# A change to a kernel

A Trainium2 kernel in raw Bass. Each change is traced through the code before it is run; then its result is given, and at the end why.

## The inputs

From the reference program:

~~~python
kernel_name = 'mk_lm_tower_d1_tok_ids512_r4_9efc51'
~~~

The reference program's inputs, by name, type and shape:

~~~text
x: int32 [32, 128]
itok_BS_0_21: int32 [32, 128]
L0_tok_W_embed: float32 [22, 128]
L0_tok_W_proj: float32 [128, 128]
L0_tok_b_proj: float32 [128]
L0_tok_W_gap: float32 [256]
L0_tok_b_gap: float32 [1]
L0_attn_Wq: float32 [8, 16]
L0_attn_Wk: float32 [8, 16]
L0_attn_Wv: float32 [8, 16, 16]
L0_attn_Wm: float32 [128, 128]
L0_ffn_Wg: float32 [128, 8]
L0_ffn_W: float32 [8, 128, 512]
L0_ffn_V: float32 [8, 128, 512]
L0_ffn_W2: float32 [8, 512, 128]
~~~

## The kernel

This version passes the check below. Parts that the changes do not touch are left out, as marked.

~~~python
import concourse.bass as bass
from concourse import mybir
from contextlib import ExitStack
def tower(nc, tok_x, tok_y, we_t, w_proj, b_proj, w_gap, b_gap, iota66, wqk_pl, wv_bd, w_m, w_g, w_up, v_up, w_down,
          eye, below, head_mask, row_consts, rank8, region0, out):
    f32 = mybir.dt.float32
    i32 = mybir.dt.int32
    ALU = mybir.AluOpType
    ACT = mybir.ActivationFunctionType
    AX = mybir.AxisListType
    NB, T, E = 32, 128, 128
    NV = we_t.shape[1]
# ... lines 13 to 29 left out
    with ctx:
        def sb(name, shape, dt=f32):
            return ctx.enter_context(nc.sbuf_tensor(name, shape, dt))
        def pb(name, shape, dt=f32):
            return ctx.enter_context(nc.psum_tensor(name, shape, dt))
        def sem(name):
            return ctx.enter_context(nc.semaphore(name))
# ... lines 37 to 68 left out
        h1 = thf
# ... lines 70 to 95 left out
            at += size
            parts.append(part.rearrange("p (a b c) -> p a b c", b=shape[1], c=shape[2]) if len(shape) == 3
                         else part.rearrange("p (a c) -> p a c", c=shape[1]))
        U, V, M, X, TH, N, C3 = parts
        free = D[:, at - (RING + 3 * ROWS) * H:at]
        tokx = TH[0:V3, SKEW:SKEW + NB * T // H, :].rearrange("p a c -> p (a c)").bitcast(i32)
        toky = free[0:NV, 0:NB * T].bitcast(i32)
        gy = free[0:V3, 0:NB * T // 2].bitcast(bf16)
        ohx, ohy = (free[0:n, NB * T * k // 2:NB * T * (k + 1) // 2].bitcast(bf16) for k, n in ((2, V3), (3, NV)))
        ye = al("ye", [128, H + 2], i32)
        te = al("te", [128, H + 2])
        yz = al("yz", [128, 1], i32)
        tz = al("tz", [128, 1])
        xz = al("xz", [128, 1])
        lz = al("lz", [128, 1])
        mz = al("mz", [128, 1])
        raw_v = al("raw_v", [E, E])
        raw_m = al("raw_m", [E, E])
        raw_below = al("raw_below", [128, 128])
        tokid = al("tokid", [128, NB, 2], i32)
        bgap2 = al("bgap2", [128, 1])
        zt = al("zt", [E, NV])
        gm = al("gm", [NV, NV])
        gpart = al("gpart", [NV, 3, NV], bf16)
        gleft = al("gleft", [NV, 2, NV])
        uv = al("uv", [NV, 2])
        cnt = al("cnt", [NV, 2, 4, NB])
        thr = al("thr", [T, NB, T])
        align.close()
        wup_hi, wup_lo, vup_hi, vup_lo = (
            sb(n, [128, NX, F], fr) for n in ("wup_hi", "wup_lo", "vup_hi", "vup_lo"))
        wdn = sb("wdn", [128, NX, FC, E])
        def parts_of(c):
            kind, e = c // NX, c % NX
            staged = stage[c % 2][:]
            hi, lo = ((wup_hi, wup_lo), (vup_hi, vup_lo))[kind]
            return hi[:, e, :], lo[:, e, :], staged
        h0q = [sb(f"h0q{k}", [T, 4, T]) for k in range(2)]
        gb = sb("gb", [T, 4, T])
        xf = sb("xf", [T, 4, T])
        xb = sb("xb", [T, 4, T])
        stage = [sb(f"stage{k}", [128, F]) for k in range(2)]
        x1 = [sb(f"x1{k}", [T, 4, T]) for k in range(2)]
        xn = [sb(f"xn{k}", [T, 4, T]) for k in range(2)]
        xnt = [sb(f"xnt{k}", [128, 512]) for k in range(2)]
        rden = sb("rden", [128, T])
        heads_sb = sb("heads_sb", [128, 4, T])
        ybuf = sb("ybuf", [T, 4, T])
        ont = [sb(f"ont{k}", [128, 5 * T]) for k in range(2)]
        x3t = sb("x3t", [128, 512])
        sq = [sb(f"sq{k}", [128, 1024]) for k in range(3)]
        pt = [sb(f"pt{k}", [128, 1024]) for k in range(2)]
        qk_hi = sb("qk_hi", [128, 128], fr)
        qk_x = sb("qk_x", [128, 128])
        qk_k = sb("qk_k", [128, 128])
        qs = [sb(f"qs{k}", [128, 128], fr) for k in range(2)]
        kx = [sb(f"kx{k}", [128, 1024], fr) for k in range(2)]
        va = [sb(f"va{k}", [128, 4, NH, 2 * HD]) for k in range(2)]
        pay = [sb(f"pay{k}", [128, 4, 2, ROW]) for k in range(3)]
        st6 = sb("st6", [128, 4, 6])
        mv = sb("mv", [128, 2, 4, 2])
        r1 = sb("r1", [128, 2, 2, 4])
# ... lines 158 to 164 stand in the diff
        ohk = sb("ohk", [128, 2, 4, NX])
        msk = sb("msk", [128, 5, NX], bf16)
        top = sb("top", [128, 2, 4])
        first = sb("first", [128, 4])
        gate = sb("gate", [128, 2, 4])
        rank = sb("rank", [128, 4, NX])
        slotf = sb("slotf", [128, 2, 4])
        slot = sb("slot", [128, NQ, 2, 4], i32)
        tilesf = sb("tilesf", [128, TILES])
        tilf = sb("tilf", [128, 2, TILES])
        past = sb("past", [128, TILES, NX])
        ones8 = sb("ones8", [128, NX])
        xrow = [stage[k // 2][:, ROW * (k % 2):ROW * (k % 2) + ROW] for k in range(4)]
        yrow = [ybuf[:, k, :] for k in range(4)]
        xcol_hi = [sb(f"xcol_hi{k}", [128, T], fr)[:, :] for k in range(2)]
        xcol_lo = [sb(f"xcol_lo{k}", [128, T], fr)[:, :] for k in range(2)]
        act_up = [sq[0][:, F * k:F * k + F] for k in range(2)]
        hid = [sq[1][:, F * k:F * k + F] for k in range(2)]
        hidt = xnt
        dest = sb("dest", [128, 4], i32)
        rowgate = sb("rowgate", [128, 4])
        ya = [sq[q // 2][:, 512 * (q % 2):512 * (q % 2) + 512].rearrange("p (b j) -> p b j", j=T)
              for q in range(NQ - 2)] + [t[:, :, :] for t in x1]
        yb = [t.rearrange("p (b j) -> p b j", j=T) if len(t.shape) == 2 else t for t in
              [pt[0][:, 0:512], pt[0][:, 512:1024], pt[1][:, 0:512], pt[1][:, 512:1024],
               h0q[0][:, :, :], h0q[1][:, :, :], gb[:, :, :], xf[:, :, :]]]
        s_in = sem("s_in")
        s_tok = sem("s_tok")
        s_oh = sem("s_oh")
        s_cnt = sem("s_cnt")
        s_small = sem("s_small")
        s_smallv = sem("s_smallv")
        s_gyp = sem("s_gyp")
        s_gy = sem("s_gy")
        s_thp = sem("s_thp")
        s_thf = sem("s_thf")
        s_thr = sem("s_thr")
        s_th = [sem(f"s_th{c}") for c in range(BLKS)]
        s_gap = sem("s_gap")
        s_edge = sem("s_edge")
        s_init = sem("s_init")
        s_above = sem("s_above")
        s_row = sem("s_row")
        s_weigh = sem("s_weigh")
        s_add = sem("s_add")
        s_lin = sem("s_lin")
        s_diff = sem("s_diff")
        s_coef = sem("s_coef")
        s_ren = sem("s_ren")
        s_lst = [sem(f"s_lst{c}") for c in range(BLKS)]
        s_zm = sem("s_zm")
        s_zl = sem("s_zl")
        s_zd = sem("s_zd")
        s_zp = sem("s_zp")
        s_e2 = sem("s_e2")
        s_out = sem("s_out")
        s_ohy = sem("s_ohy")
        s_tokx = sem("s_tokx")
        s_thw = [sem(f"s_thw{c}") for c in range(BLKS)]
        s_qkh = sem("s_qkh")
        s_stage = [sem(f"s_stage{k}") for k in range(2)]
        s_whi = sem("s_whi")
        s_wlo = sem("s_wlo")
        s_wd = sem("s_wd")
        s_wraw = sem("s_wraw")
        s_sent = sem("s_sent")
        s_rkc = sem("s_rkc")
        s_xcl = sem("s_xcl")
        s_const = sem("s_const")
        s_consts = sem("s_consts")
        s_ldq = [sem(f"s_ldq{q}") for q in range(NQ)]
        s_half = sem("s_half")
        s_h0 = sem("s_h0")
        s_ldx = [sem(f"s_ldx{q}") for q in range(NQ)]
        s_dv = sem("s_dv")
        s_xn = sem("s_xn")
# ... lines 241 to 246 stand in the diff
        s_va = sem("s_va")
        s_qkp = sem("s_qkp")
        s_qk = sem("s_qk")
        s_d = sem("s_d")
        s_sq = sem("s_sq")
        s_mn = sem("s_mn")
        s_p = sem("s_p")
        s_ptp = sem("s_ptp")
        s_pta = sem("s_pta")
        s_ptd = sem("s_ptd")
        s_o = sem("s_o")
        s_num = sem("s_num")
        s_rden = sem("s_rden")
        s_bc = sem("s_bc")
        s_on = sem("s_on")
        s_rp = sem("s_rp")
        s_h1 = sem("s_h1")
        s_x3 = sem("s_x3")
        s_x3c = sem("s_x3c")
        s_x3tp = sem("s_x3tp")
        s_x3t = sem("s_x3t")
        s_lgp = sem("s_lgp")
        s_df = sem("s_df")
        s_ex = sem("s_ex")
        s_msk = sem("s_msk")
        s_rkp = sem("s_rkp")
        s_slot = sem("s_slot")
        s_pay = sem("s_pay")
        s_pad0 = sem("s_pad0")
        s_table = sem("s_table")
        s_counts = sem("s_counts")
        s_padw = sem("s_padw")
        s_xr = [sem(f"s_xr{k}") for k in range(4)]
        s_xc = sem("s_xc")
        s_xcp = sem("s_xcp")
        s_up = sem("s_up")
        s_silu = sem("s_silu")
        s_hid = sem("s_hid")
        s_htp = sem("s_htp")
        s_ht = sem("s_ht")
        s_dn = sem("s_dn")
        s_y = sem("s_y")
        s_dest = sem("s_dest")
        s_ys = [sem(f"s_ys{k}") for k in range(4)]
        s_yl = [sem(f"s_yl{q}") for q in range(NQ)]
        s_fin = sem("s_fin")
        s_sc = [sem(f"s_sc{k}") for k in range(8)]
        block = ctx.enter_context(nc.Block())
        def need(eng, s, n):
            if n > 0:
                eng.wait_ge(s, n)
        def shifted(t, row, rows, second):
            a = t[:, row:row + rows, 0:H]
            return bass.AP(tensor=a.tensor, offset=a.offset, ap=[a.ap[0], [H + 1, rows], [1, second], [1, H]])
        def cells(t, s, lo, hi):
            return t[:, s, lo:hi]
        def span(c, h):
            lo, hi = max(c * ROWS, SKEW * h), min((c + 1) * ROWS, T + SKEW * h)
            return lo, hi
        def lane_rows(t, d, h, lo, hi):
            lo, hi = lo - SKEW * h, hi - SKEW * h
# ... lines 308 to 336 left out
        def pair(piece, n, ahead):
            if 0 <= n + ahead < NB:
                piece(n + ahead)
        def quad(piece, n, ahead):
            if (n + ahead) % 4 == 0 and 0 <= n + ahead < NB:
                piece((n + ahead) // 4)
        def late(piece, n, ahead, by):
            q = (n + ahead) // 4
            if (n + ahead) % 4 == 0 and 0 <= q < NQ - 3:
                piece(q)
            q = (n + ahead + by) // 4
            if (n + ahead + by) % 4 == 0 and NQ - 3 <= q < NQ:
                piece(q)
        def pta(n):
            return n + (n + 1) // 2
        def ptd(n):
            return n // 2
        def at_tile(k):
            return slice(k, k + 1) if isinstance(k, int) else bass.ds(k, 1)
        def round_of(k, c):
            return 16 * (k // 4 + 1) if isinstance(k, int) else (k - c) * 4 + 16
        CHUNKS = 2 * NX
        stored = [128] * (BLKS - 1) + [192]
        @block.sync
        def _(sp):
            sp.dma_start(toky[:], tok_y.partition_broadcast(NV)).then_inc(s_tok, 16)
            sp.dma_start(tokx[:], tok_x.partition_broadcast(V3)).then_inc(s_tokx, 16)
            sp.wait_ge(s_thf, NQ)
            sp.wait_ge(s_thr, NQ)
            for c in range(BLKS):
                lo, hi = c * ROWS, min((c + 1) * ROWS, T)
                sp.dma_start(th_dram[0][:, lo:hi, :].rearrange("b i j -> i b j"), thf[lo:hi, :, :]).then_inc(s_thw[c], 16)
                sp.dma_start(th_dram[1][:, T - hi:T - lo, :].rearrange("b i j -> i b j"),
                             thr[T - hi:T - lo, :, :]).then_inc(s_thw[c], 16)
                sp.wait_ge(s_thw[c], 32)
                sp.wait_ge(s_cnt, 2)
                for h in range(2):
                    lo, hi = span(c, h)
                    for d in range(2):
                        lane = 64 * h + 32 * d
                        sp.dma_start(TH[lane:lane + 32, lo:hi, :],
                                     lane_rows(th_dram, d, h, lo, hi)).then_inc(s_th[c], 16)
            def store_rows(c, first, end):
                for h in range(2):
                    lo, hi = span(c, h)
                    lo, hi = max(lo, c * ROWS + first), min(hi, c * ROWS + end)
                    if lo >= hi:
                        continue
                    at = slot_of(c, lo - c * ROWS + 1)
                    for d in range(2):
                        lanes = slice(64 * h + 32 * d, 64 * h + 32 * d + 32)
                        gauge = M[lanes, at:at + hi - lo, 1:H + 1] if d else N[lanes, lo % RING:lo % RING + hi - lo, :]
                        sp.dma_start(lane_rows(g_dram, d, h, lo, hi), gauge).then_inc(s_lst[c], 16)
                        sp.dma_start(lane_rows(x_dram, d, h, lo, hi),
                                     X[lanes, at:at + hi - lo, 1:H + 1]).then_inc(s_lst[c], 16)
            for c in range(BLKS - 1):
                sp.wait_ge(s_lin, ROWS * (c + 1))
                store_rows(c, 0, ROWS)
            sp.wait_ge(s_lin, STEPS - SKEW)
            store_rows(BLKS - 1, 0, ROWS - SKEW)
            sp.wait_ge(s_lin, STEPS)
            store_rows(BLKS - 1, ROWS - SKEW, ROWS)
# ... lines 399 to 404 stand in the diff
                sp.dma_start(h0q[q % 2][:], g_dram[0, b].rearrange("b i j -> i b j")).then_inc(s_ldq[q], 16)
                sp.dma_start(gb[:], g_dram[1, b].rearrange("b i j -> i b j")).then_inc(s_ldq[q], 16)
            def load_linear(q):
                need(sp, s_h0, q)
                b = slice(4 * q, 4 * q + 4)
                sp.dma_start(xf[:], x_dram[0, b].rearrange("b i j -> i b j")).then_inc(s_ldx[q], 16)
                sp.dma_start(xb[:], x_dram[1, b].rearrange("b i j -> i b j")).then_inc(s_ldx[q], 16)
            def load_weights(c):
                kind, e = c // NX, c % NX
                need(sp, s_whi, c - 1)
                need(sp, s_wlo, c - 1)
                sp.dma_start(stage[c % 2][:], (w_up, v_up)[kind][e]).then_inc(s_stage[c % 2], 16)
            def load_down(e):
                sp.dma_start(wdn[:, e, :, :], w_down[e].rearrange("(c p) n -> p c n", p=128)).then_inc(s_wd, 16)
            for n in STEPS_OF_ATTENTION:
                quad(load_linear, n, 14)
                quad(load_gauge, n, 17)
                if 0 <= n + 3 < CHUNKS:
                    load_weights(n + 3)
                if CHUNKS <= n < CHUNKS + NX:
                    load_down(n - CHUNKS)
            sp.wait_ge(s_pad0, 2)
            sp.dma_start(xd_dram[NX * REG:NX * REG + 128, :], padt[:]).then_inc(s_padw, 16)
            sp.wait_ge(s_whi, CHUNKS)
            sp.wait_ge(s_wlo, CHUNKS)
            def pad(e):
                sp.wait_ge(s_counts, 1)
                row = sp.value_load(tili[0:1, 2, e:e + 1], min_val=0, max_val=NX * REG)
                sp.dma_start(xd_dram[bass.ds(row, 128), :], padt[:]).then_inc(s_padw, 16)
            def rows_sent(quads, tables):
                for k in range(8):
                    sp.wait_ge(s_sc[k], 16 * quads)
                sp.wait_ge(s_table, tables)
            def load(k, c):
                row = sp.value_load(tili[0:1, 0, bass.ds(k, 1)] if not isinstance(k, int) else tili[0:1, 0, k:k + 1],
                                    min_val=0, max_val=NX * REG)
                if not (isinstance(k, int) and k < 4):
                    sp.wait_ge(s_xcp, k - 3)
                    sp.wait_ge(s_dest, k - 3)
                sp.dma_start(xrow[c], xd_dram[bass.ds(row, 128), :]).then_inc(s_xr[c], 16)
            rows_sent(HALF // 4, 1)
            for k in range(UNROLLED):
                if k == EARLY:
                    rows_sent(NQ, 2)
                    sp.wait_ge(s_padw, 16 * (NX + 1))
                load(k, k % 4)
                if 0 <= k - PADS_AT < NX:
                    pad(k - PADS_AT)
            with sp.Fori(UNROLLED, ROUNDS_END, 4) as t:
                for c in range(4):
                    load(t + c, c)
            for k in range(ROUNDS_END, TILES):
                load(k, k % 4)
            for c in range(4):
                sp.wait_ge(s_ys[c], 16 * len(range(c, TILES, 4)))
            for q in range(NQ):
                b = slice(4 * q, 4 * q + 4)
                y = y_dram.rearrange("(k b t) e -> k t b e", k=2, t=T)
                sp.dma_start(ya[q], y[0][:, b, :]).then_inc(s_yl[q], 16)
                sp.dma_start(yb[q], y[1][:, b, :]).then_inc(s_yl[q], 16)
            for q in range(NQ):
                b = slice(4 * q, 4 * q + 4)
                sp.wait_ge(s_fin, 2 * q + 2)
                sp.dma_start(out[b].rearrange("b i j -> i b j"), h1[:, b, :]).then_inc(s_out, 16)
            sp.wait_ge(s_out, 16 * NQ)
        @block.tensor
        def _(pe):
# ... lines 472 to 506 left out
            def turn_tokens(q):
                pe.wait_ge(s_xn, q + 1)
                need(pe, s_x3t, q - 4)
# ... lines 510 to 512 left out
            def project(q):
                r = q % 2
                pe.wait_ge(s_xnt, q + 1)
                need(pe, s_msk, q - 4)
# ... lines 517 to 520 left out
            def distances(n):
# ... lines 522 to 524 left out
                need(pe, s_sq, n)
# ... lines 526 to 529 left out
            def turn_and_attend(n):
                turned = n - 1
                q, k = turned // 4, turned % 4
                if n < NB:
                    pe.wait_ge(s_p, n + 1)
                    need(pe, s_pta, pta(n))
                    need(pe, s_ptd, ptd(n))
                if n > 0:
                    need(pe, s_pta, pta(n))
                    need(pe, s_ptd, ptd(n))
                    pe.wait_ge(s_va, q + 1)
                    if k == 0:
                        need(pe, s_num, 2 * q)
                    if k == 3:
                        need(pe, s_h1, q)
# ... lines 545 to 572 left out
            def turn_inputs(q):
                pe.wait_ge(s_x3, q + 1)
                pe.wait_ge(s_xnt, min(q + 5, NQ))
                need(pe, s_x3t, q)
# ... lines 577 to 579 left out
            def gate_logits(q):
                pe.wait_ge(s_x3t, q + 1)
                pe.wait_ge(s_qk, min(q + 5, NQ))
                need(pe, s_msk, q)
                need(pe, s_rkc, q)
# ... lines 585 to 660 left out
            for n in STEPS_OF_ATTENTION:
# ... lines 662 to 669 left out
                quad(turn_tokens, n, 8)
                quad(spread, n, -5)
                late(gate_logits, n, -13, 1)
                quad(merge, n, -6)
                quad(turn_inputs, n, -10)
                late(ranks, n, -15, 1)
                quad(project, n, 5)
# ... lines 677 to 688 left out
        def _(act):
# ... lines 690 to 744 left out
            def root(k, c, n):
# ... lines 746 to 748 left out
                nc.scalar.activation(r1[:, c, 0:n, :], lnv[:, c, 0:n, :], ACT.Exp, scale=-0.5).then_inc(s_root, 1)
            rounds = [0]
            def posterior(q):
                act.wait_ge(s_e2, q + 1)
                nc.scalar.activation(h0q[q % 2][:], h0q[q % 2][:], ACT.Exp).then_inc(s_half, 1)
# ... lines 754 to 761 left out
            def tokens_high(q):
                act.wait_ge(s_xntp, q + 1)
                need(act, s_qkp, q - 1)
                nc.scalar.activation(xnt[q % 2][:], ps[:, 0, :], ACT.Copy).then_inc(s_xnt, 1)
            def values(q):
                need(act, s_o, 4 * q - 4)
                act.wait_ge(s_xn, q + 1)
# ... lines 769 to 774 left out
            def qk_high(q):
                act.wait_ge(s_qkp, q + 1)
                need(act, s_qk, q)
                nc.scalar.activation(qk_hi[:], ps[:, 2, 0:T], ACT.Copy).then_inc(s_qkh, 1)
            def square(n):
                act.wait_ge(s_d, n + 1)
                need(act, s_ptp, n - 2)
# ... lines 782 to 789 left out
            def turned(n):
                act.wait_ge(s_ptp, n + 1)
                need(act, s_o, n - 1)
# ... lines 793 to 795 left out
            def numerators(q):
                act.wait_ge(s_o, 4 * q + 4)
                need(act, s_rp, q - 1)
                nc.scalar.activation(ont[q % 2][:, 0:4 * T], ps[:, 7, :], ACT.Copy).then_inc(s_num, 1)
                nc.scalar.activation(ont[q % 2][:, 4 * T:5 * T], ps[:, 1, 0:T], ACT.Copy).then_inc(s_num, 1)
            def copy_inputs(q):
                act.wait_ge(s_x3, q + 1)
                need(act, s_sent, q - 2)
                nc.scalar.activation(pay[q % 3][:, :, 1, 0:E], pay[q % 3][:, :, 0, 0:E], ACT.Copy).then_inc(s_x3c, 1)
            def inputs(q):
                act.wait_ge(s_x3tp, q + 1)
                need(act, s_lgp, q)
# ... lines 808 to 840 left out
            for n in STEPS_OF_ATTENTION:
                pair(square, n, 2)
                quad(qk_high, n, 4)
                pair(exponentials, n, 1)
                pair(turned, n, 0)
                quad(numerators, n, -4)
                quad(root_second, n, -8)
                quad(tokens_high, n, 7)
                quad(copy_inputs, n, -10)
                quad(inputs, n, -11)
                quad(root_first, n, 10)
                quad(posterior, n, 13)
                quad(values, n, 2)
                quad(gates, n, -15)
# ... lines 855 to 857 left out
                    columns(0, 0)
                k = n - START
                if 0 <= k < UNROLLED:
                    act_tile(k, k % 4, head=True)
            with act.Fori(UNROLLED, ROUNDS_END, 4) as t:
                for c in range(4):
                    act_tile(t + c, c)
            for k in range(ROUNDS_END, TILES + 1):
                act_tile(k, k % 4, tail=max(0, k - TILES + 2))
        @block.gpsimd
        def _(pool):
            pool.memset(padt[:], 0.0).then_inc(s_pad0, 1)
            pool.wait_ge(s_pad0, 1)
            pool.memset(padt[:, E:E + 1], float(2 * NB * T)).then_inc(s_pad0, 1)
            pool.iota(tili[:, 3, 0:TILES], [[1, TILES]], base=0, channel_multiplier=0)
            pool.memset(ones_sb[:], 1.0).then_inc(s_consts, 1)
            pool.iota(tokid[:], [[T, NB], [NB * T, 2]], base=0, channel_multiplier=1).then_inc(s_consts, 1)
            pool.memset(M[:, :, 0:1], NEG)
            pool.memset(X[:, :, 0:1], X0)
            pool.memset(X[:, 0, 1:H + 1], X0)
            pool.memset(spread_sb[:], 0.0)
            pool.memset(ones_f[:], 1.0).then_inc(s_init, 1)
            pool.wait_ge(s_init, 1)
            for j in range(8):
                pool.memset(spread_sb[:, j, j::8], 1.0)
            pool.memset(M[0:64, 0, 1:H + 1], NEG)
            pool.memset(M[0:64, 0, 0:1], 0.0)
            pool.memset(TH[0:64, T:STEPS, :], 0.0).then_inc(s_init, 1)
            pool.wait_ge(s_init, 2)
            pool.memset(M[64:128, 0, 1:H + 1], 0.0)
            pool.memset(TH[64:128, 0, :], 0.0)
            pool.memset(TH[64:128, 1, :], -NEG).then_inc(s_init, 1)
            for i in range(BLKS):
                for k in range(ROWS):
                    s, at = i * ROWS + k, slot_of(i, k)
                    n = N[:, s % RING, :]
                    pool.wait_ge(s_add, i * ADDS + k + 1)
                    pool.tensor_tensor(C3[:, k, 0:2, :], shifted(M, at, 1, 2),
                                       bass.AP(tensor=n.tensor, offset=n.offset,
                                               ap=[n.ap[0], [H, 1], [0, 2], [1, H]]),
                                       ALU.subtract).then_inc(s_diff, 1)
                    pool.tensor_tensor(C3[:, k, 2, :], M[:, at + 1, 0:H], n, ALU.subtract).then_inc(s_diff, 1)
            for c in range(BLKS):
                pool.wait_ge(s_lst[c], stored[c])
            pool.memset(msk[:, 4, :], 0.0)
            for r in range(2):
                pool.memset(va[r][:], 0.0).then_inc(s_consts, 1)
            pool.wait_ge(s_const, 16 * 10)
            for k in range(4):
                eye = eye_sb[:, 2 * k:2 * k + 1]
                of_heads = bass.AP(tensor=eye.tensor, offset=eye.offset, ap=[eye.ap[0], [32, 4], [1, 2], [0, HD]])
                m = pool.tensor_copy(heads_sb[:, k, :].rearrange("p (c j d) -> p c j d", j=2, d=HD), of_heads)
            m.then_inc(s_consts, 1)
            def send(q, pairs):
                pool.wait_ge(s_slot, q + 1)
                pool.wait_ge(s_x3c, q + 1)
                pool.wait_ge(s_pay, q + 1)
                for k in pairs:
                    for j in range(2):
                        pool.indirect_dma_start(xd_dram, bass.IndirectOffsetOnAxis(slot[:, q, j, k:k + 1], 0),
                                                pay[q % 3][:, k, j, :], None).then_inc(s_sc[2 * k + j], 16)
            def send_two(q):
# ... lines 920 to 925 stand in the diff
                for k in range(8):
                    pool.wait_ge(s_sc[k], 16 * q + 16)
                pool.engine_nop().then_inc(s_sent, 1)
            def scatter(k, c):
                pool.wait_ge(s_dest, k + 1)
                pool.wait_ge(s_y, k + 1)
                pool.nop(nofuse=True)
# ... lines 933 to 938 stand in the diff
                k = n - START - 3
                if k >= 0:
                    scatter(k, k % 4)
            for k in range(UNROLLED - 3, UNROLLED):
                scatter(k, k % 4)
            with pool.Fori(UNROLLED, ROUNDS_END, 4) as t:
                for c in range(4):
                    scatter(t + c, c)
            for k in range(ROUNDS_END, TILES):
                scatter(k, k % 4)
        @block.vector
        def _(dve):
            chain = [0]
            def link(ins):
                chain[0] += 1
                ins.then_inc(s_dv, 1)
                dve.wait_ge(s_dv, chain[0])
            V_ = nc.vector
            dve.wait_ge(s_small, 1)
            V_.tensor_scalar(zt[:], ps[:, 0, 0:NV], bproj_sb[:, 0:1], None, ALU.add).then_inc(s_smallv, 1)
            dve.wait_ge(s_in, 16 * 6)
            dve.wait_ge(s_tok, 16)
            V_.tensor_scalar(ohy[:], toky[:], iota_sb[0:NV, 0:1], None, ALU.is_equal).then_inc(s_ohy, 1)
            dve.wait_ge(s_small, 2)
            V_.tensor_copy(uv[:], ps[0:NV, 2, 0:2])
            link(V_.tensor_copy(gm[:], ps[0:NV, 1, 0:NV]))
            link(V_.tensor_copy(gpart[:, 0, :], gm[:]))
            link(V_.tensor_tensor(gleft[:, 0, :], gm[:], gpart[:, 0, :], ALU.subtract))
            link(V_.tensor_copy(gpart[:, 1, :], gleft[:, 0, :]))
            link(V_.tensor_tensor(gleft[:, 1, :], gleft[:, 0, :], gpart[:, 1, :], ALU.subtract))
            V_.tensor_copy(gpart[:, 2, :], gleft[:, 1, :]).then_inc(s_smallv, 1)
            dve.wait_ge(s_tokx, 16)
            V_.tensor_scalar(ohx[:], tokx[:], iota_sb[:, 0:1], None, ALU.is_equal).then_inc(s_oh, 1)
            dve.wait_ge(s_ohy, 1)
            V_.reduce_sum(cnt[:, 1, 0, :], ohy[:, :].rearrange("p (b i) -> p b i", i=T), AX.X).then_inc(s_cnt, 1)
            for q in range(8):
                dve.wait_ge(s_thf, q + 1)
                V_.tensor_copy(thr[:, 4 * q:4 * q + 4, :],
                               ps[:, q, :].rearrange("p (b j) -> p b j", j=T)[:, :, ::-1]).then_inc(s_thr, 1)
            dve.wait_ge(s_oh, 1)
            V_.reduce_sum(cnt[:, 0, 0, :], ohx[0:NV, :].rearrange("p (b i) -> p b i", i=T), AX.X).then_inc(s_cnt, 1)
            dve.wait_ge(s_cnt, 2)
            for k in range(1, 4):
                m = V_.tensor_copy(cnt[:, :, k, :], cnt[:, :, 0, :])
            m.then_inc(s_cnt, 1)
            link(V_.tensor_scalar(bgap2[:], bgap_sb[:], -2.0, None, ALU.mult))
            dve.wait_ge(s_small, 3)
            V_.tensor_scalar(n2a[:], ps[:, 0, 0:1], -2.0 / T, bgap2[:, 0:1], ALU.mult, ALU.add).then_inc(s_gap, 1)
            dve.wait_ge(s_consts, 2)
            V_.tensor_copy(tokf[:], tokid[:])
            V_.tensor_copy(run[:, 0, :], region_sb[:]).then_inc(s_consts, 1)
            dve.wait_ge(s_gap, 1)
            dve.wait_ge(s_init, 3)
            dve.wait_ge(s_consts, 3)
            def row(t, s):
                return cells(t, s, 1, H + 1)
            for i in range(BLKS):
                def best_from_above(k):
                    at = slot_of(i, k)
                    need(dve, s_row, i * ROWS + k)
                    if k == 0:
                        need(dve, s_ren, 4 * i)
                    nc.vector.scalar_tensor_tensor(above(k), cells(M, at, 0, H), n2a[:, 0:1], row(M, at),
                                                   ALU.add, ALU.max).then_inc(s_above, 1)
                def weigh(k):
                    at = slot_of(i, k)
                    need(dve, s_lin, i * ROWS + k)
                    dve.wait_ge(s_coef, 2 * (i * ROWS + k + 1))
                    if k == 0:
                        need(dve, s_ren, 4 * i)
                    x = shifted(X, at, 1, 2)
                    x = bass.AP(tensor=x.tensor, offset=x.offset, ap=[x.ap[0], x.ap[2], x.ap[3]])
                    nc.vector.tensor_tensor(U[:, k % 2], x, weights_of(i * ROWS + k)[:, 0:2, :], ALU.mult).then_inc(s_weigh, 1)
# ... lines 1012 to 1036 left out
                def sum_of_row(k):
# ... lines 1038 to 1041 left out
                    nc.vector.tensor_tensor_scan(row(X, at), weights_of(i * ROWS + k)[:, 2, :], V[:, k % 2, :], cells(X, at, 0, 1),
                                                 ALU.mult, ALU.add).then_inc(s_lin, 1)
# ... lines 1044 to 1054 left out
                if i < BLKS - 1:
# ... lines 1056 to 1063 left out
                    nc.vector.tensor_scalar(te[:], ye[:], -float(X0_BITS), LN2 / ONE, ALU.add, ALU.mult).then_inc(s_ren, 1)
                    nc.vector.tensor_scalar(from_row(X, 2).bitcast(i32), from_row(X, 0).bitcast(i32), MANTISSA, X0_BITS,
                                            ALU.bitwise_and, ALU.bitwise_or).then_inc(s_ren, 1)
                    dve.wait_ge(s_ren, 4 * i + 2)
                    nc.vector.tensor_tensor(from_row(M, 2), from_row(M, 0), te[:], ALU.add).then_inc(s_ren, 1)
            z = slot_of(BLKS - 1, ROWS)
            ends = slice(64, 96)
            dve.wait_ge(s_lin, STEPS)
            V_.tensor_scalar(xz[ends, :].bitcast(i32), X[ends, z, H:H + 1].bitcast(i32), MANTISSA, X0_BITS,
                             ALU.bitwise_and, ALU.bitwise_or).then_inc(s_zm, 1)
            V_.tensor_scalar(yz[ends, :], X[ends, z, H:H + 1].bitcast(i32), EXPONENT, None,
                             ALU.bitwise_and).then_inc(s_zm, 1)
            dve.wait_ge(s_zm, 2)
            link(V_.tensor_scalar(tz[ends, :], yz[ends, :], -float(X0_BITS), LN2 / ONE, ALU.add, ALU.mult))
            link(V_.scalar_tensor_tensor(mz[ends, :], tz[ends, :], n2a[ends, 0:1], M[ends, z, H:H + 1], ALU.add, ALU.add))
            dve.wait_ge(s_zl, 1)
            total = lz[ends, 0:1]
            V_.scalar_tensor_tensor(zdiag[ends, :],
                                    bass.AP(tensor=total.tensor, offset=total.offset, ap=[total.ap[0], [0, NB]]),
                                    mz[ends, 0:1], eye_sb[ends, ends], ALU.add, ALU.mult).then_inc(s_zd, 1)
            def over(a, n):
                return bass.AP(tensor=a.tensor, offset=a.offset, ap=[a.ap[0], a.ap[1], [0, n]])
            def each(a, n):
                return bass.AP(tensor=a.tensor, offset=a.offset, ap=[a.ap[0], [0, n], a.ap[1]])
            dve.wait_ge(s_zp, 1)
            link(V_.tensor_scalar(nvt[:], ps[:, 0, 0:NB], -1.0, LNX0, ALU.mult, ALU.add))
            def log_posterior(q):
                h = h0q[q % 2]
                dve.wait_ge(s_ldq[q], 32)
                for k in range(4):
                    m = V_.scalar_tensor_tensor(h[:, k, :], h[:, k, :], nvt[:, 4 * q + k:4 * q + k + 1],
                                                gb[:, k, ::-1], ALU.add, ALU.add)
                m.then_inc(s_e2, 1)
            def posterior(q):
                h = h0q[q % 2]
                dve.wait_ge(s_ldx[q], 32)
                link(V_.scalar_tensor_tensor(xf[:], xf[:], 1.0 / X0, xb[:, :, ::-1], ALU.mult, ALU.mult))
                dve.wait_ge(s_half, q + 1)
                V_.tensor_tensor(h[:], xf[:], h[:], ALU.mult).then_inc(s_h0, 1)
            def moments(c, src):
                for k in range(4):
                    m = V_.bn_stats(st6[:, k, :], src(k))
                link(m)
                for k in range(4):
                    m = V_.bn_aggr(mv[:, c, k, :], st6[:, k, :])
                link(m)
                m = V_.tensor_scalar(var[:, c, 0, :], mv[:, c, :, 1], EPS, None, ALU.add)
                if c == 0:
                    link(m)
                    m = V_.scalar_tensor_tensor(var[:, 0, 1, :], var[:, 0, 0, :], EPS, mv[:, 0, :, 1], ALU.mult, ALU.add)
                m.then_inc(s_var, 1)
            rounds = [0]
            def inverse_roots(c, n):
                y, r, t = var[:, c, 0:n, :], r1[:, c, 0:n, :], nwt[:, 0:n, :]
                rounds[0] += 1
                dve.wait_ge(s_root, rounds[0])
                link(V_.scalar_tensor_tensor(t, r, -0.5, r, ALU.mult, ALU.mult))
                link(V_.tensor_tensor(t, t, y, ALU.mult))
                link(V_.scalar_tensor_tensor(r, t, 1.5, r, ALU.add, ALU.mult))
            def first_moments(q):
                dve.wait_ge(s_h0, q + 1)
                moments(0, lambda k: h0q[q % 2][:, k, :])
# ... lines 1126 to 1143 stand in the diff
                link(V_.scalar_tensor_tensor(qk_x[:], qk_hi[:].bitcast(f32), rowc_sb[:, 0:1], ps[:, 2, 0:T],
                                             ALU.mult, ALU.add))
                V_.tensor_scalar(qs[q % 2][:], qk_x[:], rowc_sb[:, 1:2], rowc_sb[:, 2:3], ALU.mult, ALU.add)
                link(V_.tensor_scalar(qk_k[:], qk_x[:], rowc_sb[:, 3:4], rowc_sb[:, 4:5], ALU.mult, ALU.add))
                V_.tensor_tensor(kx[q % 2][:].rearrange("p (h s) -> p h s", s=T), each(qk_k[:], NH),
                                 over(mask_sb[:], T), ALU.mult).then_inc(s_qk, 1)
            def nearest(n):
                dve.wait_ge(s_sq, n + 1)
                need(dve, s_p, n - 2)
                V_.tensor_reduce(mn[:, n % 3, :], sq[n % 3][:].rearrange("p (h s) -> p h s", s=T), AX.X, ALU.min).then_inc(s_mn, 1)
            def turned(n):
                if n % 2:
                    dve.wait_ge(s_ptp, n + 1)
                    need(dve, s_o, n - 1)
                    V_.tensor_copy(pt[n % 2][:, 512:1024], ps[:, 6, :]).then_inc(s_ptd, 1)
            def denominators(q):
                dve.wait_ge(s_num, 2 * q + 1)
                need(dve, s_bc, q)
                V_.reciprocal(rden[:], ont[q % 2][:, 0:T]).then_inc(s_rden, 1)
            def normalise(q):
                dve.wait_ge(s_bc, q + 1)
# ... lines 1165 to 1170 stand in the diff
            def second_moments(q):
                dve.wait_ge(s_h1, q + 1)
                moments(1, lambda k: h1[:, 4 * q + k, :])
            def second_norms(q):
                inverse_roots(1, 1)
                need(dve, s_sent, q - 2)
                for k in range(4):
                    m = V_.tensor_scalar(pay[q % 3][:, k, 0, 0:E], h1[:, 4 * q + k, :], mv[:, 1, k, 0:1], r1[:, 1, 0, k:k + 1],
                                         ALU.subtract, ALU.mult)
                m.then_inc(s_x3, 1)
            def pick(src, k):
                link(V_.tensor_reduce(top[:, k, :], src, AX.X, ALU.max))
                link(V_.tensor_tensor(eq[:], src, over(top[:, k, :], NX), ALU.is_equal))
                link(V_.tensor_tensor(eq[:], eq[:], each(rank8_sb[:], 4), ALU.mult))
                link(V_.tensor_reduce(first[:], eq[:], AX.X, ALU.max))
                link(V_.tensor_tensor(ohk[:, k], each(rank8_sb[:], 4), over(first[:], NX), ALU.is_equal))
            def logits():
                return ps[:, 2, 256:288].rearrange("p (b e) -> p b e", e=NX)
            def choose_first(q):
                dve.wait_ge(s_lgp, q + 1)
                pick(logits(), 0)
            def choose_second(q):
                link(V_.scalar_tensor_tensor(lg2[:], ohk[:, 0], -1e30, logits(), ALU.mult, ALU.add))
                pick(lg2[:], 1)
                V_.tensor_tensor(msk[:, 0:4, :], ohk[:, 0], ohk[:, 1], ALU.add).then_inc(s_msk, 1)
                V_.tensor_tensor(gate[:, 0, :], top[:, 1, :], top[:, 0, :], ALU.subtract).then_inc(s_df, 1)
            def read_ranks(q):
                dve.wait_ge(s_rkp, q + 1)
                dve.wait_ge(s_qkh, min(q + 6, NQ))
                need(dve, s_rkc, q)
                V_.tensor_tensor(rank[:], ps[:, 2, 320:320 + 4 * NX].rearrange("p (b e) -> p b e", e=NX), each(run[:, q, :], 4), ALU.add)
                V_.tensor_tensor(run[:, q + 1, :], ps[:, 2, 320 + 4 * NX:320 + 5 * NX], run[:, q, :], ALU.add).then_inc(s_rkc, 1)
            def places(q):
                dve.wait_ge(s_rkc, q + 1)
                both = ohk[:, :, :, :].rearrange("p j b e -> p j (b e)")
                link(V_.tensor_tensor(both, both, each(rank[:].rearrange("p b e -> p (b e)"), 2), ALU.mult))
                link(V_.tensor_reduce(slotf[:], ohk[:], AX.X, ALU.add))
                V_.tensor_copy(slot[:, q], slotf[:]).then_inc(s_slot, 1)
            def gate_weights(q):
                V_.tensor_copy(pay[q % 3][:, :, :, E:E + 1].rearrange("p b j o -> p b (j o)"), tokf[:, 4 * q:4 * q + 4, :])
                weights = [pay[q % 3][:, :, j, E + 1:ROW].rearrange("p b o -> p (b o)") for j in range(2)]
                dve.wait_ge(s_ex, q + 1)
                if q < NQ - 3:
                    link(V_.tensor_scalar(gate[:, 0, :], gate[:, 1, :], 1.0, None, ALU.add))
                    link(V_.reciprocal(weights[0], gate[:, 0, :]))
                    V_.tensor_tensor(weights[1], weights[0], gate[:, 1, :], ALU.mult).then_inc(s_pay, 1)
                else:
                    V_.tensor_scalar(weights[0], gate[:, 1, :], -0.5, 0.5, ALU.mult, ALU.add)
                    V_.tensor_scalar(weights[1], gate[:, 1, :], 0.5, 0.5, ALU.mult, ALU.add).then_inc(s_pay, 1)
            def weights_low(c):
                hi, lo, staged = parts_of(c)
                dve.wait_ge(s_whi, c + 1)
                V_.tensor_tensor(lo, staged, hi.bitcast(f32), ALU.subtract).then_inc(s_wlo, 1)
            counts, tiles, ends, jump, done, starts = (tl[:, k, :] for k in range(6))
            def tile_experts(first, count):
                at = slice(0, count)
                link(V_.tensor_tensor_scan(ends, ones8[:], tiles, 0.0, ALU.mult, ALU.add))
                link(V_.tensor_tensor(past[:, at, :], over(tilesf[:, at], NX), each(ends, count), ALU.is_ge))
                link(V_.tensor_reduce(tilf[:, 0, at], past[:, at, 0:NX - 1], AX.X, ALU.add))
                V_.tensor_copy(tili[:, 1, first:first + count], tilf[:, 0, at])
            def tile_jumps(gap, count):
                at = slice(0, count)
                link(V_.tensor_tensor(past[:, at, :], past[:, at, :], each(gap, count), ALU.mult))
                link(V_.tensor_reduce(tilf[:, 1, at], past[:, at, :], AX.X, ALU.add))
            def early_counts():
# ... lines 1236 to 1242 left out
                link(V_.tensor_scalar(jump, tiles, -1.0, float(REG // 128), ALU.mult, ALU.add))
            def early_tiles():
# ... lines 1245 to 1248 left out
                V_.tensor_scalar(tili[:, 0, at], tilf[:, 1, at], 128.0, None, ALU.mult).then_inc(s_table, 1)
            def early_done():
                link(V_.tensor_tensor(starts, ends, tiles, ALU.subtract))
                link(V_.tensor_scalar(starts, starts, -1.0, float(EARLY), ALU.mult, ALU.add))
# ... lines 1253 to 1259 left out
            def other_counts():
                link(V_.tensor_copy(tiles, tili[:, 2, 2 * NX:3 * NX]))
                link(V_.tensor_tensor(tiles, tiles, done, ALU.subtract))
                link(V_.tensor_scalar(jump, tiles, -1.0, float(REG // 128), ALU.mult, ALU.add))
# ... lines 1264 to 1267 left out
            def other_rows():
# ... lines 1269 to 1271 left out
                V_.tensor_scalar(tili[:, 0, EARLY:TILES], tilf[:, 1, at], 128.0, float(NX * REG),
                                 ALU.mult, ALU.min).then_inc(s_table, 1)
            def hidden(k, c):
# ... lines 1275 to 1278 left out
                V_.tensor_tensor(hid[c % 2], act_up[c % 2], ps[:, 4, :], ALU.mult).then_inc(s_hid, 1)
# ... lines 1280 to 1291 left out
            def gated(k, c):
# ... lines 1293 to 1295 left out
                V_.tensor_scalar(yrow[c], ps[:, 7, 0:E], rowgate[:, c:c + 1], None, ALU.mult).then_inc(s_y, 1)
# ... lines 1297 to 1305 left out
            for n in STEPS_OF_ATTENTION:
                pair(nearest, n, 2)
                quad(normalise, n, -6)
                late(read_ranks, n, -16, 1)
                quad(queries_keys, n, 4)
                quad(residual, n, -7)
                late(second_moments, n, -7, -1)
                quad(log_posterior, n, 15)
                pair(turned, n, 0)
                quad(second_norms, n, -9)
                late(choose_first, n, -14, 1)
                quad(choose_second, n, -14)
                quad(first_norms, n, 9)
                quad(posterior, n, 11)
                quad(first_moments, n, 10)
                quad(denominators, n, -4)
                late(places, n, -16, 1)
                quad(gate_weights, n, -16)
# ... lines 1324 to 1339 left out
            for q in range(NQ):
                b = slice(4 * q, 4 * q + 4)
                dve.wait_ge(s_yl[q], 32)
                V_.tensor_tensor(h1[:, b, :], h1[:, b, :], ya[q], ALU.add).then_inc(s_fin, 1)
                dve.wait_ge(s_fin, 2 * q + 1)
                V_.tensor_tensor(h1[:, b, :], h1[:, b, :], yb[q], ALU.add).then_inc(s_fin, 1)
# ... lines 1346 to 1396 left out
~~~

## The check

Each version is built for the chip and then run in the instruction-level simulator with its race detector on. The run must end, and the outputs must be finite and agree with the reference within bounds. A version can fail by a data race, a semaphore race, a deadlock, NaN or inf, wrong values, a read of memory that it has not written, or a refusal by the build. The simulator fills memory that was never written with NaN and refuses most reads of bytes that still belong to an earlier tile. The race detector takes semaphore waits and drains, with what follows from them, as order. Queue order serves between TensorE's matmuls and transposes, except in the row-tile case below; on another engine it does not order a compute instruction's write after an earlier compute instruction's read, whatever the distance. It also counts as data races, when nothing orders them, two engines on one PSUM bank and 32-partition quadrant, reads included; two matmuls from different row tiles of one tiling mode into one bank and quadrant; and two Pool instructions in which different Q7 cores both read or both write the same 16 partitions, the cores being counted from each operand's start partition. A wait on an engine's compute instruction covers its earlier compute instructions. Most reads of SBUF or PSUM bytes last written under another tensor's name are refused, padding included.

## Change 1, to the kernel above

~~~diff
--- before.py
+++ after.py
@@ -158,7 +158,7 @@
         var = sb("var", [128, 2, 2, 4])
         lnv = sb("lnv", [128, 2, 2, 4])
         nwt = sb("nwt", [128, 2, 4])
-        hs = sb("hs", [128, 2, 4])
+        hs = sb("hs", [128, 2, 2, 4])
         mn = sb("mn", [128, 3, NH])
         lg2 = sb("lg2", [128, 4, NX])
         eq = sb("eq", [128, 4, NX])
@@ -241,6 +241,7 @@
         s_var = sem("s_var")
         s_lnv = sem("s_lnv")
         s_root = sem("s_root")
+        s_hs = sem("s_hs")
         s_hx = sem("s_hx")
         s_xntp = sem("s_xntp")
         s_xnt = sem("s_xnt")
@@ -399,6 +400,7 @@
             for c in range(BLKS):
                 sp.wait_ge(s_lst[c], stored[c])
             def load_gauge(q):
+                need(sp, s_xn, q - 1)
                 need(sp, s_hx, q - 1)
                 need(sp, s_e2, q)
                 b = slice(4 * q, 4 * q + 4)
@@ -920,6 +922,12 @@
                 send(q, (0, 1))
             def send_others(q):
                 send(q, (2, 3))
+            def inputs_normed(q):
+                pool.wait_ge(s_hs, q + 1)
+                for k in range(4):
+                    m = pool.tensor_scalar(h1[:, 4 * q + k, :], h0q[q % 2][:, k, :], hs[:, q % 2, 0, k:k + 1],
+                                           hs[:, q % 2, 1, k:k + 1], ALU.mult, ALU.add)
+                m.then_inc(s_hx, 1)
             def sent(q):
                 if q + 3 >= NQ:
                     return
@@ -933,6 +941,7 @@
                 pool.indirect_dma_start(y_dram, bass.IndirectOffsetOnAxis(dest[:, c:c + 1], 0), yrow[c], None,
                                         bounds_check=2 * NB * T - 1, oob_is_err=False).then_inc(s_ys[c], 16)
             for n in STEPS_OF_ATTENTION:
+                quad(inputs_normed, n, 9)
                 quad(sent, n, -18)
                 quad(send_two, n, -16)
                 quad(send_others, n, -17)
@@ -1126,18 +1135,15 @@
             def first_norms(q):
                 h = h0q[q % 2]
                 inverse_roots(0, 2)
-                V_.tensor_scalar(hs[:, 0, :], r1[:, 0, 0, :], 1.0, None, ALU.add)
-                link(V_.scalar_tensor_tensor(hs[:, 1, :], mv[:, 0, :, 0], -1.0, r1[:, 0, 0, :], ALU.mult, ALU.mult))
+                need(dve, s_hx, q - 1)
+                V_.tensor_scalar(hs[:, q % 2, 0, :], r1[:, 0, 0, :], 1.0, None, ALU.add)
+                V_.scalar_tensor_tensor(hs[:, q % 2, 1, :], mv[:, 0, :, 0], -1.0, r1[:, 0, 0, :], ALU.mult, ALU.mult).then_inc(s_hs, 1)
                 need(dve, s_va, q - 1)
                 need(dve, s_xntp, q - 1)
                 for k in range(4):
                     m = V_.tensor_scalar(xn[q % 2][:, k, :], h[:, k, :], mv[:, 0, k, 0:1], r1[:, 0, 1, k:k + 1],
                                          ALU.subtract, ALU.mult)
                 m.then_inc(s_xn, 1)
-                for k in range(4):
-                    m = V_.tensor_scalar(h1[:, 4 * q + k, :], h[:, k, :], hs[:, 0, k:k + 1], hs[:, 1, k:k + 1],
-                                         ALU.mult, ALU.add)
-                m.then_inc(s_hx, 1)
             def queries_keys(q):
                 dve.wait_ge(s_qkh, q + 1)
                 need(dve, s_d, 4 * q - 4)
@@ -1165,6 +1171,7 @@
                 V_.tensor_tensor(ont[q % 2][:, T:5 * T], ont[q % 2][:, T:5 * T], ps[:, 1, :], ALU.mult).then_inc(s_on, 1)
             def residual(q):
                 dve.wait_ge(s_rp, q + 1)
+                dve.wait_ge(s_hx, q + 1)
                 b = slice(4 * q, 4 * q + 4)
                 V_.tensor_tensor(h1[:, b, :], h1[:, b, :], ps[:, 1, :].rearrange("p (b j) -> p b j", j=T),
                                  ALU.add).then_inc(s_h1, 1)
~~~

### Trace

**Step 1. The hunks.**
- `hs` grows from `[128, 2, 4]` to `[128, 2, 2, 4]`, adding a leading slot index. That is 32 more bytes per partition.
- A semaphore `s_hs` is added.
- `load_gauge(q)` on SP gains `need(sp, s_xn, q - 1)` before its DMAs into `h0q[q % 2]` and `gb`.
- Pool gains `inputs_normed(q)`: it waits on `s_hs`, reads `h0q[q % 2]` and `hs[:, q % 2]`, writes four blocks of `h1`, and increments `s_hx` once.
- The Pool loop gains `quad(inputs_normed, n, 9)` before its other pieces.
- `first_norms` on Vector waits for `s_hx` at q - 1, writes the slotted `hs`, and increments `s_hs` in place of a `link`. Its four `h1` writes and their `s_hx` increment are removed.
- `residual` on Vector gains `dve.wait_ge(s_hx, q + 1)`.

**Step 2. Space and semaphore count.** The growth of 32 bytes is small and the total cannot be formed. The printed semaphores come to about 135, plus three lists of `BLKS`, and one is added. The Trainium skill's overview gives 256 semaphores on the core, of which some are reserved. `BLKS` is set in omitted lines, so the exact sum is not available. `T` is 128 and each block holds several rows. Nothing printed points to an overflow.

**Step 3. Legality of the Pool instruction.** Does any operand lie in PSUM? `h0q`, `hs` and `h1` (which is `thf`) are read and written elsewhere as SBUF, and the `h1` stores go by DMA. The output is `[128, 128]` fp32, the input is `[T, T]` of `h0q`, and both scalars are `[128, 1]` slices of one fp32 tensor. The GPSIMD page of the Trainium skill forbids PSUM. It describes fp32 elementwise work on each core's own 16 partitions. All operands start at partition 0 and cover 128 rows, so core j touches the same 16 partitions in all four instructions. No core reads what another wrote.

**Step 4. Producer to Pool.** Is `hs` complete when Pool reads it? Vector writes part 0 with `tensor_scalar`, then part 1 with `.then_inc(s_hs, 1)`. Pool waits for `s_hs >= q + 1`, and a wait on an engine's compute instruction covers its earlier compute instructions, so part 0 is covered too. For q = 0 the wait is 1, for q = 3 it is 4, for q = 7 it is 8 (`NB` is 32, so `NQ` is 8). The same wait covers `V_.tensor_tensor(h[:], xf[:], h[:], ALU.mult)` of `posterior(q)`, which runs two steps earlier on Vector. The source block is therefore final. Only Vector increments `s_hs`.

**Step 5. Reuse of `hs`.** Quad q writes slot `q % 2`, last read by Pool for quad q - 2. Trips 0 and 1 need nothing. Trip 2 waits for `s_hx >= 1`, after `inputs_normed(0)`; trip 7 waits for 6, after quad 5. The increment sits on the fourth Pool instruction and covers the three before it. The slot count matches the wait.

**Step 6. The removed `link`.** Did it protect anything else? It ordered the `hs` writes before the Vector reads in the removed loop; no Vector instruction reads `hs` now. Both `link` and its increment leave together, so `chain[0]` and `s_dv` stay equal. The `xn` instructions read `mv`, `h` and `r1`; `inverse_roots` ends with a `link` after the `r` write.
Next come later writes over those reads. `mv[:, 0]` is rewritten by `bn_aggr` in `first_moments(q + 1)`, after `link(m)` on `bn_stats`, and that self-wait covers the `xn` and `hs` reads. `r1[:, 0]` is rewritten by Scalar's `root`. Its lines before the `Exp` are omitted, but that work uses `var` of the next quad, signalled by `s_var` from an instruction after these reads. The `s_root` protocol itself is untouched.

**Step 7. Refill of `h0q`.** `load_gauge(q)` overwrites the buffer that quad q - 2 used. It now has two late readers there: Vector's `xn` loop and Pool. `need(sp, s_xn, q - 1)` covers the former and `need(sp, s_hx, q - 1)` the latter. At q = 2 both values are 1; at q = 7 both are 6. Later writes to the buffer by `log_posterior`, Scalar's `Exp` and `posterior` follow `s_ldq`, so they inherit both orders.

**Step 8. The last use of `h0q`.** SP's final loop loads `yb[4]` and `yb[5]` into `h0q[0]` and `h0q[1]`, while SP itself has waited for `s_hx` only up to 6. Could the reads of quads 6 and 7 be unordered? Vector's `residual(7)` waits for `s_hx >= 8`. Pool's last scatters wait for `s_y`, incremented by later Vector instructions, and SP waits for the full `s_ys` of those scatters before the `yb` loads. The chain runs Pool reads, `s_hx`, Vector, `s_y`, scatter, `s_ys`, SP. It closes.

**Step 9. `h1` itself.** Its bytes are `thf`, read earlier by the `th_dram` stores. SP waits `s_thw[c] >= 32` before the later gauge loads; Vector waits for `s_ldq`, then signals `s_hs`. Pool's first write therefore lies after those reads, and the tensor name is the same. The next access is `residual(q)`, which both reads and writes the quad; its new wait orders both. `second_moments`, `second_norms` and the final adds follow `s_h1` or Vector's later waits. Vector and Pool otherwise touch different quads of `h1`, hence different bytes.

**Step 10. Deadlock.** `inputs_normed(q)` and `first_norms(q)` both stand at n = 4q - 9. `residual(q)` is at 4q + 7, sixteen steps later. `first_norms(q)` needs `inputs_normed(q - 2)`, at 4q - 17. The Pool queue also holds sends. `send_two(q)` at 4q + 16 needs `places` and `gate_weights`, in Vector's step 4q + 16 or 4q + 15. In a step with n divisible by 4, Vector reaches these without `first_norms` or `residual`, which occur at n equal to 3 modulo 4. `second_norms(q)` at 4q + 9 needs `sent(q - 3)`, at 4q + 6. Before that point Pool waits only for norms and sends of earlier steps.
For SP, `load_gauge(q)` stands at 4q - 17 and needs `first_norms(q - 2)`, also 4q - 17, whose own loads stand at 4q - 25 and 4q - 22. At the start, n = -9 comes after -17, so all engines run quad 0. Pool's last norm is at n = 19. Scatters start at `START + 3`; `START` is omitted, but their Vector sources depend on later routing work. No cycle appears.

**Step 11. Arithmetic.** The value is `h0 * (r + 1) + (-mean * r)`, with scalar order `ALU.mult`, `ALU.add`, exactly as removed. Slot and k indices agree between writer and reader.

**Step 12. Weighing.** No fault was followed to an end. The riskiest new access is Pool's read of `h0q` and `hs` beside later refills. It is closed by `need(sp, s_hx, q - 1)`, `need(dve, s_hx, q - 1)` and, for the last quads, the `s_hx` wait in `residual` with the `s_ys` waits. The remaining doubt lies in omitted lines that may touch `h1` or `s_hx`. The forecast is a pass.

Verdict before the run: it passes the check (chance of passing: 87 in 100).

### Result

The version passed the check. It also gave the right result on a Trainium2 chip.

## Why change 1 passed

A near version failed with a data race:

~~~text
RaceCondition: Single-core race (core 0)
WRITE(h0q0) without proper synchronization with prior op READ(h0q0) which is DVE instruction #740, but this WRITE is only synchronized with DVE instructions through #739. The current op is SDMA packets on HWDGE queue of SP (qSPDynamicHW) engines 0,1,2,3,4,5,6,7,8,9,10,11,12,13,14,15 (#84 on engine 0).
[cut]
~~~

From that version to this one:

~~~diff
--- before.py
+++ after.py
@@ -401,4 +401,5 @@
                 sp.wait_ge(s_lst[c], stored[c])
             def load_gauge(q):
+                need(sp, s_xn, q - 1)
                 need(sp, s_hx, q - 1)
                 need(sp, s_e2, q)
~~~

The place most easily broken is the refill of `h0q`. In the kernel before the change, Vector ran the `xn` loop and then the `h1` loop, whose last instruction incremented `s_hx`. SP's `need(sp, s_hx, q - 1)` therefore covered both sets of reads.

The change moves the `h1` loop to Pool. Pool waits for `s_hs`, which Vector increments before the `xn` loop, so `s_hx` now proves Pool's reads and nothing about the `xn` reads. `need(sp, s_e2, q)` does not help: for q = 2 it is met by `log_posterior(1)` at n = -11, while `first_norms(0)` stands at n = -9.

`need(sp, s_xn, q - 1)` restores the order: at q = 2 it waits for 1, from the last `xn` instruction of quad 0. The near version lacks only that line. Its message names an SP-queue DMA write of `h0q0` against a read by DVE #740, synchronized only through #739. Likely #739 is the `hs` write carrying `s_hs` and #740 the first `xn` read; the message gives no source line.

The deciding rule, from the stated check, is that a wait on an engine's compute instruction covers it and that engine's earlier compute instructions, never later ones. Pool's reads are held by the kept `s_hx` wait. The version also gave the right result on the chip; the near version on a chip is not run.

The trace in hindsight. The forecast was right. Step 7 decided it: it gave the two readers of `h0q` separate waits, `s_xn` for Vector and `s_hx` for Pool, with value 1 at q = 2 and 6 at q = 7. It did not say why `s_hx` no longer covers Vector, namely that `s_hs` precedes the `xn` loop, and step 12 left the `s_xn` wait out of its closing list. Step 2 on `BLKS`, step 6 on the start of `root`, and step 10 on `START` rested on left-out lines. The pass settles that the build accepts the kernel, that its semaphores fit, and that this run met no deadlock or reported race in those places.

To carry over. When a block that read a shared buffer and raised its release semaphore moves to another engine, list the readers left behind. Check whether the moved increment still follows them, and if it does not, look for a separate wait on their own completion before the buffer is refilled.
